# A change to a kernel

A Trainium2 kernel in Tile. Each change is traced through the code before it is run; then its result is given, and at the end why.

## The inputs

From the reference program:

~~~python
kernel_name = 'mk_xattn_seq_d4_seqx_r8_d3ba6f'
~~~

The reference program's inputs, by name, type and shape:

~~~text
x: float32 [32, 64, 256]
ctx_2048: float32 [32, 64, 256]
mask_1x1xSxS2_fc1: float32 [1, 1, 64, 64]
mask_Bx1xSxS2_ff1: float32 [32, 1, 64, 64]
mask_BxS2_bf1: bool [32, 64]
L0_xattn_ln1_s: float32 [256]
L0_xattn_ln1_b: float32 [256]
L0_xattn_w_qkv: float32 [256, 768]
L0_xattn_b_qkv: float32 [768]
L0_xattn_w_ao: float32 [256, 256]
L0_xattn_b_ao: float32 [256]
L0_xattn_ln2_s: float32 [256]
L0_xattn_ln2_b: float32 [256]
L0_xattn_w_q: float32 [256, 256]
L0_xattn_b_q: float32 [256]
L0_xattn_w_kv: float32 [256, 512]
L0_xattn_b_kv: float32 [512]
L0_xattn_w_co: float32 [256, 256]
L0_xattn_b_co: float32 [256]
L0_xattn_ln3_s: float32 [256]
L0_xattn_ln3_b: float32 [256]
L0_xattn_w1: float32 [256, 1024]
L0_xattn_b1: float32 [1024]
L0_xattn_w2: float32 [1024, 256]
L0_xattn_b2: float32 [256]
L1_xattn_ln1_w: float32 [256]
L1_xattn_ln1_b: float32 [256]
L1_xattn_ln2_w: float32 [256]
L1_xattn_ln2_b: float32 [256]
L1_xattn_maa_x: float32 [256]
L1_xattn_maa_w1: float32 [256, 160]
L1_xattn_maa_w2: float32 [5, 32, 256]
L1_xattn_maa_stack: float32 [1, 5, 256]
L1_xattn_time_decay: float32 [256]
L1_xattn_td_w1: float32 [256, 64]
L1_xattn_td_w2: float32 [64, 256]
L1_xattn_u: float32 [32, 8, 1]
L1_xattn_Wr: float32 [256, 256]
L1_xattn_Wk: float32 [256, 256]
L1_xattn_Wv: float32 [256, 256]
L1_xattn_Wg: float32 [256, 256]
L1_xattn_Wo: float32 [256, 256]
L1_xattn_gn_w: float32 [256]
L1_xattn_gn_b: float32 [256]
L1_xattn_ffn_maa_k: float32 [256]
L1_xattn_ffn_maa_r: float32 [256]
L1_xattn_Wfk: float32 [256, 256]
L1_xattn_Wfr: float32 [256, 256]
L1_xattn_Wfv: float32 [256, 256]
L2_xattn_ln1_scale: float32 [256]
L2_xattn_ln1_offset: float32 [256]
L2_xattn_wq1: float32 [256, 2048]
L2_xattn_bq1: float32 [2048]
L2_xattn_wk1: float32 [256, 2048]
L2_xattn_bk1: float32 [2048]
L2_xattn_wv1: float32 [256, 2048]
L2_xattn_bv1: float32 [2048]
L2_xattn_wo1: float32 [2048, 256]
L2_xattn_bo1: float32 [256]
L2_xattn_bias_k1: float32 [1, 1, 16, 128]
L2_xattn_bias_v1: float32 [1, 1, 16, 128]
L2_xattn_ln2_scale: float32 [256]
L2_xattn_ln2_offset: float32 [256]
L2_xattn_wq2: float32 [256, 2048]
L2_xattn_bq2: float32 [2048]
L2_xattn_wk2: float32 [256, 2048]
L2_xattn_bk2: float32 [2048]
L2_xattn_wv2: float32 [256, 2048]
L2_xattn_bv2: float32 [2048]
L2_xattn_wo2: float32 [2048, 256]
L2_xattn_bo2: float32 [256]
L2_xattn_bias_k2: float32 [1, 1, 16, 128]
L2_xattn_bias_v2: float32 [1, 1, 16, 128]
L2_xattn_ln_mlp_scale: float32 [256]
L2_xattn_ln_mlp_offset: float32 [256]
L2_xattn_w_fc1: float32 [256, 1024]
L2_xattn_b_fc1: float32 [1024]
L2_xattn_w_fc2: float32 [1024, 256]
L2_xattn_b_fc2: float32 [256]
L3_xattn_ln1_w: float32 [256]
L3_xattn_ln1_b: float32 [256]
L3_xattn_q_w: float32 [256, 256]
L3_xattn_q_b: float32 [256]
L3_xattn_k_w: float32 [256, 256]
L3_xattn_k_b: float32 [256]
L3_xattn_v_w: float32 [256, 256]
L3_xattn_v_b: float32 [256]
L3_xattn_cproj_w: float32 [256, 256]
L3_xattn_cproj_b: float32 [256]
L3_xattn_ln2_w: float32 [256]
L3_xattn_ln2_b: float32 [256]
L3_xattn_fc_w: float32 [256, 1024]
L3_xattn_fc_b: float32 [1024]
L3_xattn_proj_w: float32 [1024, 256]
L3_xattn_proj_b: float32 [256]
~~~

## The kernel

This version passes the check below.

~~~python
import math
from contextlib import ExitStack
import concourse.bass as bass
import concourse.tile as tile
from concourse import mybir
from concourse._compat import with_exitstack
F32 = mybir.dt.float32
U8 = mybir.dt.uint8
AF = mybir.ActivationFunctionType
ALU = mybir.AluOpType
AX = mybir.AxisListType
P = 128
B, S, D = 32, 64, 256
NT = B * S
G = 4
GT = NT // G
GB = B // G
NC = D // P
EPS = 1e-05
FMAX = 3.4028234663852886e38
WSLOT = 2048
C_ID, C_ONES, C_HB, C_HB8, C_SEL, C_GAT, C_M0, C_M1 = 0, 128, 256, 384, 512, 1536, 2560, 2561
C_N = 2562
VECS = [
    ("L0_xattn_ln1_s", 2), ("L0_xattn_ln1_b", 2), ("L0_xattn_b_qkv", 6), ("L0_xattn_b_ao", 2),
    ("L0_xattn_ln2_s", 2), ("L0_xattn_ln2_b", 2), ("L0_xattn_b_q", 2), ("L0_xattn_b_kv", 4),
    ("L0_xattn_b_co", 2), ("L0_xattn_ln3_s", 2), ("L0_xattn_ln3_b", 2), ("L0_xattn_b1", 8),
    ("L0_xattn_b2", 2),
    ("L1_xattn_ln1_w", 2), ("L1_xattn_ln1_b", 2), ("L1_xattn_ln2_w", 2), ("L1_xattn_ln2_b", 2),
    ("L1_xattn_maa_x", 2), ("L1_xattn_maa_stack", 10), ("L1_xattn_time_decay", 2),
    ("L1_xattn_u", 2), ("L1_xattn_gn_w", 2), ("L1_xattn_gn_b", 2), ("L1_xattn_ffn_maa_k", 2),
    ("L1_xattn_ffn_maa_r", 2),
    ("L2_xattn_ln1_scale", 2), ("L2_xattn_ln1_offset", 2), ("L2_xattn_bq1", 16),
    ("L2_xattn_bk1", 16), ("L2_xattn_bo1", 2), ("L2_xattn_bias_k1", 16), ("L2_xattn_bias_v1", 16),
    ("L2_xattn_ln2_scale", 2), ("L2_xattn_ln2_offset", 2), ("L2_xattn_bq2", 16),
    ("L2_xattn_bk2", 16), ("L2_xattn_bo2", 2), ("L2_xattn_bias_k2", 16), ("L2_xattn_bias_v2", 16),
    ("L2_xattn_ln_mlp_scale", 2), ("L2_xattn_ln_mlp_offset", 2), ("L2_xattn_b_fc1", 8),
    ("L2_xattn_b_fc2", 2),
    ("L3_xattn_ln1_w", 2), ("L3_xattn_ln1_b", 2), ("L3_xattn_q_b", 2), ("L3_xattn_k_b", 2),
    ("L3_xattn_v_b", 2), ("L3_xattn_cproj_b", 2), ("L3_xattn_ln2_w", 2), ("L3_xattn_ln2_b", 2),
    ("L3_xattn_fc_b", 8), ("L3_xattn_proj_b", 2),
]
VAT, _n = {}, 0
for _name, _c in VECS:
    VAT[_name] = _n
    _n += _c
NV = _n
L0A, L0B, L0C, L0D, L1A, L1B, L1C, L2A = 0, 1, 2, 3, 4, 5, 6, 7
L2F1, L2F2, L3A, L3B, L3C, NSLOT = 23, 24, 25, 26, 27, 28
@with_exitstack
def kernel_body(
    ctx: ExitStack,
    tc: tile.TileContext,
    xT: bass.AP,
    cT: bass.AP,
    s0: bass.AP,
    m_self: bass.AP,
    m_cross: bass.AP,
    m_key: bass.AP,
    vecs: bass.AP,
    vrow: bass.AP,
    wts: bass.AP,
    cst: bass.AP,
    out: bass.AP,
    upto: int = 4,
):
    nc = tc.nc
    V, A, PL, PE = nc.vector, nc.scalar, nc.gpsimd, nc.tensor
    cp = ctx.enter_context(tc.tile_pool(name="cp", bufs=1))
    xp = ctx.enter_context(tc.tile_pool(name="xp", bufs=1))
    wp = ctx.enter_context(tc.tile_pool(name="wp", bufs=5))
    lp = ctx.enter_context(tc.tile_pool(name="lp", bufs=2))
    ps1 = ctx.enter_context(tc.tile_pool(name="ps1", bufs=4, space=bass.MemoryType.PSUM))
    ps2 = ctx.enter_context(tc.tile_pool(name="ps2", bufs=2, space=bass.MemoryType.PSUM))
    def bank(name):
        return ps1.tile([P, 512], F32, tag="b1", name=name)
    def banks(name):
        return ps2.tile([P, 2, 512], F32, tag="b2", name=name)
    ct = cp.tile([P, C_N], F32, name="ct")
    nc.sync.dma_start(ct[:, :C_SEL], cst[:, :C_SEL])
    nc.sync.dma_start(ct[:, C_SEL:], cst[:, C_SEL:])
    vt = cp.tile([P, NV], F32, name="vt")
    nc.sync.dma_start(vt, vecs)
    eps = cp.tile([P, 1], F32, name="eps")
    V.memset(eps, EPS)
    ident = ct[:, C_ID : C_ID + P]
    ones = ct[:, C_ONES : C_ONES + P]
    hb = ct[:, C_HB : C_HB + P]
    hb8 = ct[:, C_HB8 : C_HB8 + P]
    m0 = ct[:, C_M0 : C_M0 + 1]
    m1 = ct[:, C_M1 : C_M1 + 1]
    def vec(name, i=0):
        at = VAT[name] + i
        return vt[:, at : at + 1]
    xs, cs = [], []
    for g in range(G):
        xg = xp.tile([P, NC, GT], F32, name=f"x{g}")
        nc.sync.dma_start(xg, xT[:, g])
        xs.append(xg)
        if g == 0:
            w_first = wp.tile([P, WSLOT], F32, tag="w", name="w_first")
            nc.sync.dma_start(w_first, wts[L0A])
    for g in range(G):
        cg = xp.tile([P, NC, GT], F32, name=f"c{g}")
        nc.gpsimd.dma_start(cg, cT[:, g])
        cs.append(cg)
    def slot(i):
        if i == L0A:
            return w_first
        w = wp.tile([P, WSLOT], F32, tag="w", name=f"w{i}")
        nc.sync.dma_start(w, wts[i])
        return w
    def linear(ps, w, at, n, m, y, k=NC, cols=P):
        for kc in range(k):
            o = at + kc * n + m * P
            PE.matmul(ps, w[:, o : o + cols], y[:, kc, :], start=(kc == 0), stop=(kc == k - 1))
    def norm(xg, mat, wname, bname, pool, nm, shared=True, y=None):
        xc = pool.tile([P, NC, GT], F32, tag="n_xc", name=f"xc_{nm}")
        sq = pool.tile([P, NC, GT], F32, tag="n_sq", name=f"sq_{nm}")
        if y is None:
            y = pool.tile([P, NC, GT], F32, tag="n_y", name=f"y_{nm}")
        if shared:
            mp = bank(f"mp_{nm}")
            for c in range(NC):
                PE.matmul(mp, mat, xg[:, c, :], start=(c == 0), stop=(c == NC - 1))
            V.tensor_tensor(xc, xg, mp.unsqueeze(1).to_broadcast([P, NC, GT]), ALU.subtract)
            A.activation(sq, xc, AF.Square)
            vp = bank(f"vp_{nm}")
            for c in range(NC):
                PE.matmul(vp, mat, sq[:, c, :], start=(c == 0), stop=(c == NC - 1))
            rs = pool.tile([P, GT], F32, tag="n_rs", name=f"rs_{nm}")
            A.activation(rs, vp, AF.Sqrt, bias=eps)
            V.reciprocal(rs, rs)
            PL.tensor_tensor(y, xc, rs.unsqueeze(1).to_broadcast([P, NC, GT]), ALU.mult)
        else:
            mp = banks(f"mp_{nm}")
            for c in range(NC):
                PE.matmul(mp[:, c, :], mat, xg[:, c, :], start=True, stop=True)
            V.tensor_tensor(xc, xg, mp, ALU.subtract)
            A.activation(sq, xc, AF.Square)
            vp = banks(f"vp_{nm}")
            for c in range(NC):
                PE.matmul(vp[:, c, :], mat, sq[:, c, :], start=True, stop=True)
            A.activation(sq, vp, AF.Sqrt, bias=eps)
            V.reciprocal(sq, sq)
            PL.tensor_tensor(y, xc, sq, ALU.mult)
        for c in range(NC):
            V.tensor_scalar(y[:, c, :], y[:, c, :], vec(wname, c), vec(bname, c), ALU.mult, ALU.add)
        return y
    def softmax(s, src, n, keys, pool, nm, scale=1.0):
        mx = pool.tile([P, n], F32, tag="sm_mx", name=f"mx_{nm}")
        V.tensor_reduce(mx, src, AX.X, ALU.max)
        mb = mx
        if len(src.shape) == 4:
            mb = mx.rearrange("p (a b) -> p a b", a=src.shape[1])
        to = s
        if len(src.shape) == 4:
            to = s.rearrange("p (a b) k -> p a b k", a=src.shape[1])
        V.tensor_tensor(to, src, mb.unsqueeze(len(mb.shape)).to_broadcast(list(src.shape)), ALU.subtract)
        A.activation(s, s, AF.Exp, scale=scale)
        sm = pool.tile([P, n], F32, tag="sm_sum", name=f"sm_{nm}")
        V.tensor_reduce(sm, s, AX.X, ALU.add)
        V.reciprocal(sm, sm)
        return sm
    def transposed(p, pool, nm):
        tp = bank(f"tp_{nm}")
        for bp in range(4):
            PE.transpose(tp[:, bp * P : (bp + 1) * P], p[:, 2 * bp : 2 * bp + 2, :], ident)
        pt = pool.tile([P, 4, P], F32, tag="pt", name=f"pt_{nm}")
        A.copy(pt.rearrange("p a b -> p (a b)"), tp)
        return pt
    def attn16(g, yq, ykv, wq, wk, wv, bq, bk, bv, masked, pool, nm):
        qb = pool.tile([P, NC, GB, 2, S], F32, tag="qb", name=f"qb_{nm}")
        kT = pool.tile([P, NC, GT], F32, tag="kT", name=f"kT_{nm}")
        v = pool.tile([P, 4, D], F32, tag="v", name=f"v_{nm}")
        oT = pool.tile([P, NC, GT], F32, tag="oT", name=f"oT_{nm}")
        for c in range(NC):
            qp = bank(f"qp_{nm}_{c}")
            linear(qp, wq[0], wq[1], wq[2], wq[3] + c, yq)
            qv = qp.rearrange("p (b q) -> p b q", b=GB)
            V.tensor_scalar(qb[:, c, :, 0, :], qv, bq[c], m0, ALU.add, ALU.mult)
            V.tensor_scalar(qb[:, c, :, 1, :], qv, bq[c], m1, ALU.add, ALU.mult)
            kp = bank(f"kp_{nm}_{c}")
            linear(kp, wk[0], wk[1], wk[2], wk[3] + c, ykv)
            A.activation(kT[:, c, :], kp, AF.Identity, bias=bk[c])
        for h in range(2):
            vp = bank(f"vp_{nm}_{h}")
            for i in range(2):
                bp = 2 * h + i
                for kc in range(NC):
                    o = wv[1] + kc * wv[2] + wv[3] * P
                    PE.matmul(
                        vp[:, i * D : (i + 1) * D], ykv[:, kc, bp * P : (bp + 1) * P],
                        wv[0][:, o : o + D], start=(kc == 0), stop=(kc == NC - 1),
                    )
            A.copy(v[:, 2 * h : 2 * h + 2, :].rearrange("p a d -> p (a d)"), vp)
        for c in range(NC):
            pv = banks(f"pv_{nm}_{c}")
            for r in range(4):
                pr = 4 * c + r
                rows = slice(32 * r, 32 * r + 32)
                sp = bank(f"sp_{nm}_{pr}")
                for b in range(GB):
                    PE.matmul(
                        sp[:, b * S : (b + 1) * S], qb[rows, c, b, :, :],
                        kT[rows, c, b * S : (b + 1) * S], start=True, stop=True,
                    )
                s = pool.tile([P, GB, S], F32, tag="s", name=f"s_{nm}_{pr}", bufs=4)
                masked(s, sp.rearrange("p (b k) -> p b k", b=GB))
                rc = softmax(s, s, GB, S, pool, f"{nm}_{pr}")
                PL.tensor_tensor(s, s, rc.unsqueeze(2).to_broadcast([P, GB, S]), ALU.mult)
                pt = transposed(s, pool, f"{nm}_{pr}")
                for b2 in range(2):
                    half = slice(64 * b2, 64 * b2 + 64)
                    for bp in range(4):
                        PE.matmul(
                            pv[rows, b2, bp * P : (bp + 1) * P], v[half, bp, 32 * pr : 32 * pr + 32],
                            pt[half, bp, :], start=True, stop=True,
                        )
            pvv = pv.rearrange("p a (b h q) -> p (a b) h q", h=2, q=S)
            t = pool.tile([P, GB, S], F32, tag="ot", name=f"ot_{nm}_{c}")
            V.tensor_scalar(t, pvv[:, :, 0, :], m0, bv[c], ALU.mult, ALU.add)
            ov = oT[:, c, :].rearrange("p (b a q) -> p b a q", a=2, q=S)
            for b2 in range(2):
                V.scalar_tensor_tensor(
                    ov[:, :, b2, :], pvv[:, 4 * b2 : 4 * b2 + 4, 1, :], m1,
                    t[:, 4 * b2 : 4 * b2 + 4, :], ALU.mult, ALU.add,
                )
        return oT
    def add_linear(xg, w, at, n, y, k, bias, nm):
        for m in range(NC):
            ps = bank(f"al_{nm}_{m}")
            linear(ps, w, at, n, m, y, k)
            if bias is None:
                V.tensor_tensor(xg[:, m, :], ps, xg[:, m, :], ALU.add)
            else:
                V.scalar_tensor_tensor(xg[:, m, :], ps, bias[m], xg[:, m, :], ALU.add, ALU.add)
    def mlp(xg, y, w1, w2, b1, b2, func, pool, nm):
        h = pool.tile([P, 8, GT], F32, tag="hm", name=f"hm_{nm}", bufs=1)
        for m in range(8):
            ps = bank(f"h_{nm}_{m}")
            linear(ps, w1, 0, 1024, m, y)
            A.activation(h[:, m, :], ps, func, bias=vec(b1, m))
        add_linear(xg, w2, 0, D, h, 8, [vec(b2, 0), vec(b2, 1)], nm)
    def cols(name, at=0):
        return [vec(name, at), vec(name, at + 1)]
    with ExitStack() as st:
        kp0 = st.enter_context(tc.tile_pool(name="kp0", bufs=1))
        p0 = st.enter_context(tc.tile_pool(name="p0", bufs=2))
        ms = kp0.tile([P, S], F32, name="ms")
        mc = kp0.tile([P, B, S], F32, name="mc")
        for h in range(2):
            nc.scalar.dma_start(ms[64 * h : 64 * h + 64, :], m_self)
            nc.gpsimd.dma_start(mc[64 * h : 64 * h + 64, :, :], m_cross)
        ns = kp0.tile([P, S], F32, name="ns")
        V.tensor_scalar(ns, ms, 10000.0, -10000.0, ALU.mult, ALU.add)
        V.tensor_scalar_mul(ms, ms, 0.25)
        ncr = kp0.tile([P, B, S], F32, name="ncr")
        V.tensor_scalar(ncr, mc, 10000.0, -10000.0, ALU.mult, ALU.add)
        V.tensor_scalar_mul(mc, mc, 0.25)
        wa, wb, wc, wd = slot(L0A), slot(L0B), slot(L0C), slot(L0D)
        for g in range(G):
            xg = xs[g]
            def mask_self(s, sp):
                V.tensor_tensor(s, sp, ms.unsqueeze(1).to_broadcast([P, GB, S]), ALU.mult)
                PL.tensor_tensor(s, s, ns.unsqueeze(1).to_broadcast([P, GB, S]), ALU.add)
            def mask_cross(s, sp, g=g):
                V.tensor_tensor(s, sp, mc[:, g * GB : (g + 1) * GB, :], ALU.mult)
                PL.tensor_tensor(s, s, ncr[:, g * GB : (g + 1) * GB, :], ALU.add)
            y = norm(xg, ones, "L0_xattn_ln1_s", "L0_xattn_ln1_b", lp, f"a{g}")
            bn = "L0_xattn_b_qkv"
            o = attn16(
                g, y, y, (wa, 0, 768, 0), (wa, 0, 768, 2), (wa, 0, 768, 4),
                cols(bn, 0), cols(bn, 2), cols(bn, 4), mask_self, p0, f"a{g}",
            )
            add_linear(xg, wa, 1536, D, o, NC, cols("L0_xattn_b_ao"), f"a{g}")
            y = norm(xg, ones, "L0_xattn_ln2_s", "L0_xattn_ln2_b", lp, f"b{g}")
            bn = "L0_xattn_b_kv"
            o = attn16(
                g, y, cs[g], (wb, 0, D, 0), (wb, 512, 512, 0), (wb, 512, 512, 2),
                cols("L0_xattn_b_q"), cols(bn, 0), cols(bn, 2), mask_cross, p0, f"b{g}",
            )
            add_linear(xg, wb, 1536, D, o, NC, cols("L0_xattn_b_co"), f"b{g}")
            y = norm(xg, ones, "L0_xattn_ln3_s", "L0_xattn_ln3_b", lp, f"c{g}")
            mlp(xg, y, wc, wd, "L0_xattn_b1", "L0_xattn_b2", AF.Gelu_apprx_tanh, p0, f"c{g}")
    if upto < 2:
        for g in range(G):
            nc.sync.dma_start(out[:, g], xs[g])
        return
    def bt(ap):
        return ap.rearrange("p (b t) -> p b t", b=GB)
    def cbt(ap):
        return ap.rearrange("p c (b t) -> p (c b) t", b=GB)
    def shift(sx, xa, cg, t):
        sv, xv = cbt(sx), cbt(xa)
        PL.tensor_tensor(sv[:, :, 1:], xv[:, :, :-1], xv[:, :, 1:], ALU.subtract)
        PL.tensor_tensor(sv[:, :, 0:1], cbt(cg)[:, :, t : t + 1], xv[:, :, 0:1], ALU.subtract)
    with tc.tile_pool(name="k1", bufs=1) as k1, tc.tile_pool(name="p1", bufs=1) as p1:
        s0t = k1.tile([P, NC, 8, B], F32, name="s0t")
        nc.scalar.dma_start(s0t, s0)
        wa, wb, wc = slot(L1A), slot(L1B), slot(L1C)
        for g in range(G):
            xg, cg = xs[g], cs[g]
            def big(tag, bufs=1, g=g):
                return p1.tile([P, NC, GT], F32, tag=tag, name=f"{tag}_{g}", bufs=bufs)
            xa = norm(xg, ones, "L1_xattn_ln1_w", "L1_xattn_ln1_b", lp, f"d{g}")
            sx = big("sx", 2)
            shift(sx, xa, cg, 1)
            xx = big("xm", 3)
            for c in range(NC):
                V.scalar_tensor_tensor(
                    xx[:, c, :], sx[:, c, :], vec("L1_xattn_maa_x", c), xa[:, c, :], ALU.mult, ALU.add
                )
            t5 = p1.tile([P, GT], F32, tag="t5", name=f"t5_{g}", bufs=2)
            t5b = p1.tile([32, GT], F32, tag="t5b", name=f"t5b_{g}", bufs=2)
            ps = bank(f"t5p_{g}")
            linear(ps, wa, 0, 160, 0, xx)
            A.activation(t5, ps, AF.Tanh)
            ps = bank(f"t5bp_{g}")
            linear(ps[:32, :], wa, 0, 160, 1, xx, cols=32)
            A.activation(t5b, ps[:32, :], AF.Tanh)
            def mixed(f, g=g, t5=t5, t5b=t5b, sx=sx, xa=xa):
                xm = p1.tile([P, NC, GT], F32, tag="xm", name=f"xm_{g}_{f}", bufs=3)
                for c in range(NC):
                    mp = bank(f"mp_{g}_{f}_{c}")
                    if f < 4:
                        rows = slice(32 * f, 32 * f + 32)
                        PE.matmul(mp, wa[rows, 448 + c * P : 448 + (c + 1) * P], t5[rows, :], start=True, stop=True)
                    else:
                        PE.matmul(mp, wa[:32, 704 + c * P : 704 + (c + 1) * P], t5b, start=True, stop=True)
                    V.scalar_tensor_tensor(
                        xm[:, c, :], mp, vec("L1_xattn_maa_stack", 2 * f + c), sx[:, c, :], ALU.add, ALU.mult
                    )
                PL.tensor_tensor(xm, xm, xa, ALU.add)
                return xm
            xw = mixed(1)
            dw = p1.tile([64, GT], F32, tag="dw", name=f"dw_{g}")
            ps = bank(f"dwp_{g}")
            linear(ps[:64, :], wa, 320, 64, 0, xw, cols=64)
            A.activation(dw, ps[:64, :], AF.Tanh)
            ws = big("ws")
            PL.memset(cbt(ws)[:, :, 0:1], 0.0)
            for c in range(NC):
                ps = bank(f"wp_{g}_{c}")
                PE.matmul(ps, wa[:64, 960 + c * P : 960 + (c + 1) * P], dw, start=True, stop=True)
                e = p1.tile([P, GT], F32, tag="e", name=f"e_{g}_{c}")
                A.activation(e, ps, AF.Exp, bias=vec("L1_xattn_time_decay", c))
                A.activation(bt(ws[:, c, :])[:, :, 1:], bt(e)[:, :, :-1], AF.Exp, scale=-1.0)
            k, v, r, gt = big("k"), big("v"), big("r"), big("gt")
            xk = mixed(0)
            for c in range(NC):
                ps = bank(f"kp1_{g}_{c}")
                linear(ps, wb, 0, D, c, xk)
                A.copy(k[:, c, :], ps)
            xv = mixed(2)
            for c in range(NC):
                ps = bank(f"vp1_{g}_{c}")
                linear(ps, wb, 512, D, c, xv)
                A.copy(v[:, c, :], ps)
            xr = mixed(3)
            for c in range(NC):
                ps = bank(f"rp1_{g}_{c}")
                linear(ps, wb, 1024, D, c, xr)
                A.copy(r[:, c, :], ps)
            xgt = mixed(4)
            for c in range(NC):
                ps = bank(f"gp1_{g}_{c}")
                linear(ps, wb, 1536, D, c, xgt)
                A.activation(gt[:, c, :], ps, AF.Silu)
            yo = big("yo")
            for c in range(NC):
                op = bank(f"op_{g}_{c}")
                for j in range(8):
                    vj = bank(f"vj_{g}_{c}_{j}")
                    PE.matmul(vj, ct[:, C_SEL + j * P : C_SEL + (j + 1) * P], v[:, c, :], start=True, stop=True)
                    a = p1.tile([P, GT], F32, tag="a", name=f"a_{g}_{c}_{j}", bufs=3)
                    PL.tensor_copy(bt(a)[:, :, 0:1], s0t[:, c, j, g * GB : (g + 1) * GB].unsqueeze(2))
                    V.tensor_tensor(
                        bt(a)[:, :, 1:], bt(vj)[:, :, :-1], bt(k[:, c, :])[:, :, :-1], ALU.mult
                    )
                    V.tensor_tensor_scan(a, ws[:, c, :], a, 0.0, ALU.mult, ALU.add)
                    PL.tensor_tensor(a, a, r[:, c, :], ALU.mult)
                    PE.matmul(op, ct[:, C_GAT + j * P : C_GAT + (j + 1) * P], a, start=(j == 0), stop=(j == 7))
                ruk = p1.tile([P, GT], F32, tag="ruk", name=f"ruk_{g}_{c}", bufs=2)
                V.scalar_tensor_tensor(ruk, r[:, c, :], vec("L1_xattn_u", c), k[:, c, :], ALU.mult, ALU.mult)
                bp = bank(f"bp_{g}_{c}")
                PE.matmul(bp, hb, ruk, start=True, stop=True)
                V.tensor_tensor(yo[:, c, :], bp, v[:, c, :], ALU.mult)
                V.tensor_tensor(yo[:, c, :], op, yo[:, c, :], ALU.add)
            og = norm(yo, hb8, "L1_xattn_gn_w", "L1_xattn_gn_b", lp, f"gn{g}", shared=False)
            PL.tensor_tensor(og, og, gt, ALU.mult)
            add_linear(xg, wc, 0, D, og, NC, None, f"d{g}")
            xa = norm(xg, ones, "L1_xattn_ln2_w", "L1_xattn_ln2_b", lp, f"e{g}")
            sx = big("sx", 2)
            shift(sx, xa, cg, 0)
            xk, xr = big("xm", 3), big("xm", 3)
            for c in range(NC):
                V.scalar_tensor_tensor(
                    xk[:, c, :], sx[:, c, :], vec("L1_xattn_ffn_maa_k", c), xa[:, c, :], ALU.mult, ALU.add
                )
                V.scalar_tensor_tensor(
                    xr[:, c, :], sx[:, c, :], vec("L1_xattn_ffn_maa_r", c), xa[:, c, :], ALU.mult, ALU.add
                )
            kk, rr = big("k"), big("r")
            for c in range(NC):
                ps = bank(f"kk_{g}_{c}")
                linear(ps, wc, 512, D, c, xk)
                A.activation(kk[:, c, :], ps, AF.Relu)
                ps = bank(f"rr_{g}_{c}")
                linear(ps, wc, 1024, D, c, xr)
                A.activation(rr[:, c, :], ps, AF.Sigmoid)
            PL.tensor_tensor(kk, kk, kk, ALU.mult)
            for c in range(NC):
                ps = bank(f"kv_{g}_{c}")
                linear(ps, wc, 1536, D, c, kk)
                V.tensor_tensor(rr[:, c, :], ps, rr[:, c, :], ALU.mult)
            PL.tensor_tensor(xg, xg, rr, ALU.add)
    if upto < 3:
        for g in range(G):
            nc.sync.dma_start(out[:, g], xs[g])
        return
    def bias_attn(a, qd, g, h, wqk, wvo, vb, pool):
        nm = f"{a}{qd}{g}"
        v = pool.tile([P, 4, 512], F32, tag="v2", name=f"v2_{nm}")
        for bp in range(4):
            ps = bank(f"v2p_{nm}_{bp}")
            for kc in range(NC):
                PE.matmul(
                    ps, cs[g][:, kc, bp * P : (bp + 1) * P], wvo[:, 512 * kc : 512 * kc + 512],
                    start=(kc == 0), stop=(kc == NC - 1),
                )
            V.tensor_tensor(v[:, bp, :], ps, vb, ALU.add)
        o = pool.tile([P, 4, GT], F32, tag="o2", name=f"o2_{nm}")
        for pp in range(2):
            q = pool.tile([P, 2, GT], F32, tag="q2", name=f"q2_{nm}_{pp}")
            k = pool.tile([P, 2, GB, S + 1], F32, tag="k2", name=f"k2_{nm}_{pp}")
            for h2 in range(2):
                hd = 4 * qd + 2 * pp + h2
                ps = bank(f"q2p_{nm}_{pp}_{h2}")
                linear(ps, wqk, 0, 512, 2 * pp + h2, h)
                A.activation(q[:, h2, :], ps, AF.Identity, bias=vec(f"L2_xattn_bq{a}", hd))
                ps = bank(f"k2p_{nm}_{pp}_{h2}")
                linear(ps, wqk, 1024, 512, 2 * pp + h2, cs[g])
                V.tensor_scalar_add(k[:, h2, :, :S], bt(ps), vec(f"L2_xattn_bk{a}", hd))
                PL.tensor_copy(
                    k[:, h2, :, S : S + 1],
                    vec(f"L2_xattn_bias_k{a}", hd).unsqueeze(1).to_broadcast([P, GB, 1]),
                )
            sp = banks(f"s2p_{nm}_{pp}")
            for b in range(GB):
                for h2 in range(2):
                    PE.matmul(
                        sp[64 * h2 : 64 * h2 + 64, b // 4, (b % 4) * (S + 1) : (b % 4 + 1) * (S + 1)],
                        q[:, h2, b * S : (b + 1) * S], k[:, h2, b, :], start=True, stop=True,
                    )
            s = pool.tile([P, GB, S + 1], F32, tag="s2", name=f"s2_{nm}_{pp}")
            src = sp[:, :, : 4 * (S + 1)].rearrange("p a (b k) -> p a b k", k=S + 1)
            rc = softmax(s, src, GB, S + 1, pool, f"{nm}_{pp}", scale=1.0 / math.sqrt(128.0))
            pn = pool.tile([P, GB, S], F32, tag="pn", name=f"pn_{nm}_{pp}")
            PL.tensor_tensor(pn, s[:, :, :S], rc.unsqueeze(2).to_broadcast([P, GB, S]), ALU.mult)
            pt = transposed(pn, pool, f"{nm}_{pp}")
            pv = [bank(f"pv2_{nm}_{pp}_{b2}") for b2 in range(2)]
            for h2 in range(2):
                hc = slice((2 * pp + h2) * P, (2 * pp + h2 + 1) * P)
                for bp in range(4):
                    for b2 in range(2):
                        half = slice(64 * b2, 64 * b2 + 64)
                        at = h2 * 256 + bp * S
                        PE.matmul(
                            pv[b2][:, at : at + S], v[half, bp, hc], pt[half, bp, h2 * S : (h2 + 1) * S],
                            start=True, stop=True,
                        )
            for h2 in range(2):
                hd = 4 * qd + 2 * pp + h2
                ov = o[:, 2 * pp + h2, :].rearrange("p (b a q) -> p b a q", a=2, q=S)
                bv = vec(f"L2_xattn_bias_v{a}", hd)
                src = [t[:, h2 * 256 : h2 * 256 + 256].rearrange("p (b q) -> p b q", q=S) for t in pv]
                A.activation(ov[:, :, 0, :], src[0], AF.Identity, bias=bv)
                V.tensor_scalar_add(ov[:, :, 1, :], src[1], bv)
        bo = cols(f"L2_xattn_bo{a}") if qd == 0 else None
        add_linear(xs[g], wvo, 1024, D, o, 4, bo, f"o2{nm}")
    for a in (1, 2):
        with tc.tile_pool(name=f"k2{a}", bufs=1) as k2, tc.tile_pool(name=f"p2{a}", bufs=2) as p2:
            hs = []
            for g in range(G):
                h = k2.tile([P, NC, GT], F32, name=f"h{a}{g}")
                norm(xs[g], ones, f"L2_xattn_ln{a}_scale", f"L2_xattn_ln{a}_offset", lp, f"f{a}{g}", y=h)
                hs.append(h)
            for qd in range(4):
                wqk = slot(L2A + 8 * (a - 1) + 2 * qd)
                wvo = slot(L2A + 8 * (a - 1) + 2 * qd + 1)
                at = slice(512 * qd, 512 * qd + 512)
                vb = p2.tile([P, 512], F32, tag="vb", name=f"vb_{a}_{qd}")
                vs = p2.tile([P, 512], F32, tag="vs", name=f"vs_{a}_{qd}")
                nc.sync.dma_start(vb, vrow[a - 1, 0:1, at].to_broadcast([P, 512]))
                nc.sync.dma_start(vs, vrow[a - 1, 1:2, at].to_broadcast([P, 512]))
                PL.tensor_tensor(vb, vb, vs, ALU.subtract)
                for g in range(G):
                    bias_attn(a, qd, g, hs[g], wqk, wvo, vb, p2)
    with tc.tile_pool(name="p2m", bufs=2) as p2:
        wa, wb = slot(L2F1), slot(L2F2)
        for g in range(G):
            y = norm(xs[g], ones, "L2_xattn_ln_mlp_scale", "L2_xattn_ln_mlp_offset", lp, f"h{g}")
            mlp(xs[g], y, wa, wb, "L2_xattn_b_fc1", "L2_xattn_b_fc2", AF.Gelu, p2, f"h{g}")
    if upto < 4:
        for g in range(G):
            nc.sync.dma_start(out[:, g], xs[g])
        return
    with tc.tile_pool(name="k3", bufs=1) as k3, tc.tile_pool(name="p3", bufs=2) as p3:
        mu = k3.tile([P, NT], U8, name="mu")
        nc.scalar.dma_start(mu, m_key.to_broadcast([P, NT]))
        mk = k3.tile([P, B, S], F32, name="mk")
        V.tensor_scalar(mk.rearrange("p b k -> p (b k)"), mu, 1.0, FMAX, ALU.subtract, ALU.mult)
        wa, wb, wc = slot(L3A), slot(L3B), slot(L3C)
        for g in range(G):
            xg = xs[g]
            def mask_keys(s, sp, g=g):
                V.scalar_tensor_tensor(s, sp, 0.25, mk[:, g * GB : (g + 1) * GB, :], ALU.mult, ALU.add)
            y = norm(xg, ones, "L3_xattn_ln1_w", "L3_xattn_ln1_b", lp, f"i{g}")
            o = attn16(
                g, y, cs[g], (wa, 0, D, 0), (wa, 512, D, 0), (wa, 1024, D, 0),
                cols("L3_xattn_q_b"), cols("L3_xattn_k_b"), cols("L3_xattn_v_b"), mask_keys, p3, f"i{g}",
            )
            add_linear(xg, wa, 1536, D, o, NC, cols("L3_xattn_cproj_b"), f"i{g}")
            y = norm(xg, ones, "L3_xattn_ln2_w", "L3_xattn_ln2_b", lp, f"j{g}")
            mlp(xg, y, wb, wc, "L3_xattn_fc_b", "L3_xattn_proj_b", AF.Gelu_apprx_tanh, p3, f"j{g}")
            nc.sync.dma_start(out[:, g], xg)
def _constants():
    import numpy as np
    c = np.zeros((P, C_N), np.float32)
    i = np.arange(P)
    head = i // 8
    same = head[:, None] == head[None, :]
    c[:, C_ID : C_ID + P] = np.eye(P)
    c[:, C_ONES : C_ONES + P] = 1.0 / D
    c[:, C_HB : C_HB + P] = same
    c[:, C_HB8 : C_HB8 + P] = same / 8.0
    for j in range(8):
        sel = same & ((i % 8) == j)[:, None]
        c[:, C_SEL + j * P : C_SEL + (j + 1) * P] = sel
        c[:, C_GAT + j * P : C_GAT + (j + 1) * P] = sel.T
    c[:, C_M0] = (i // 16) % 2 == 0
    c[:, C_M1] = (i // 16) % 2 == 1
    return c
def _layout(inputs):
    import numpy as np
    f = {k: np.asarray(v) for k, v in inputs.items()}
    def rows(w):
        return w.reshape(-1, P, w.shape[1]).transpose(1, 0, 2).reshape(P, -1)
    def tall(w):
        return np.concatenate([w, np.zeros((P - w.shape[0], w.shape[1]), w.dtype)], 0)
    def slot(*parts):
        w = np.concatenate(parts, 1)
        return np.concatenate([w, np.zeros((P, WSLOT - w.shape[1]), w.dtype)], 1)
    l0 = {k[9:]: v for k, v in f.items() if k.startswith("L0_xattn_")}
    l1 = {k[9:]: v for k, v in f.items() if k.startswith("L1_xattn_")}
    l2 = {k[9:]: v for k, v in f.items() if k.startswith("L2_xattn_")}
    l3 = {k[9:]: v for k, v in f.items() if k.startswith("L3_xattn_")}
    w2 = l1["maa_w2"]
    slots = [
        slot(rows(l0["w_qkv"]), rows(l0["w_ao"])),
        slot(rows(l0["w_q"]), rows(l0["w_kv"]), rows(l0["w_co"])),
        slot(rows(l0["w1"])),
        slot(rows(l0["w2"])),
        slot(rows(l1["maa_w1"]), rows(l1["td_w1"]), w2[:4].reshape(P, D), tall(w2[4]), tall(l1["td_w2"])),
        slot(*(rows(l1[n].T) for n in ("Wk", "Wv", "Wr", "Wg"))),
        slot(*(rows(l1[n].T) for n in ("Wo", "Wfk", "Wfr", "Wfv"))),
    ]
    for a in "12":
        for q in range(4):
            at = slice(512 * q, 512 * q + 512)
            slots.append(slot(rows(l2["wq" + a][:, at]), rows(l2["wk" + a][:, at])))
            slots.append(slot(rows(l2["wv" + a][:, at]), rows(l2["wo" + a][at])))
    slots += [
        slot(rows(l2["w_fc1"])),
        slot(rows(l2["w_fc2"])),
        slot(*(rows(l3[n]) for n in ("q_w", "k_w", "v_w", "cproj_w"))),
        slot(rows(l3["fc_w"])),
        slot(rows(l3["proj_w"])),
    ]
    def feature_major(x):
        return x.reshape(G, GT, NC, P).transpose(3, 0, 2, 1)
    ctx = f["ctx_2048"]
    arrays = {
        "xT": feature_major(f["x"]),
        "cT": feature_major(ctx),
        "s0": ctx[:, 2:10].reshape(B, NC, P, 8).transpose(2, 1, 3, 0),
        "m_self": f["mask_1x1xSxS2_fc1"].reshape(S, S),
        "m_cross": f["mask_Bx1xSxS2_ff1"].reshape(B, S, S).transpose(1, 0, 2),
        "m_key": np.ascontiguousarray(f["mask_BxS2_bf1"]).view(np.uint8).reshape(1, NT),
        "vecs": np.concatenate([f[n].reshape(-1, P).T for n, _ in VECS], 1),
        "vrow": np.stack([np.stack([l2[f"b{v}"].reshape(-1), l2[f"bias_v{a}"].reshape(-1)]) for a, v in (("1", "v1"), ("2", "v2"))]),
        "wts": np.stack(slots),
        "cst": _constants(),
    }
    return {k: np.ascontiguousarray(v) for k, v in arrays.items()}
def build(arrays, upto=4):
    import concourse.bacc as bacc
    nc = bacc.Bacc("TRN2", target_bir_lowering=False, num_devices=1)
    args = [
        nc.dram_tensor(f"in_{n}", a.shape, mybir.dt.from_np(a.dtype), kind="ExternalInput").ap()
        for n, a in arrays.items()
    ]
    args.append(nc.dram_tensor("out_0", (P, G, NC, GT), F32, kind="ExternalOutput").ap())
    with tile.TileContext(nc) as tc:
        kernel_body(tc, *args, upto=upto)
    return nc
def kernel(**inputs):
    from concourse.bass_utils import run_bass_kernel_spmd
    arrays = _layout(inputs)
    nc = build(arrays)
    r = run_bass_kernel_spmd(nc, [{f"in_{n}": a for n, a in arrays.items()}], core_ids=[0])
    got = r.results[0]["out_0"]
    return got.transpose(1, 3, 2, 0).reshape(B, S, D)
~~~

## The check

Each version is built for the chip and then run in the instruction-level simulator with its race detector on. The run must end, and the outputs must be finite and agree with the reference within bounds. A version can fail by a data race, a semaphore race, a deadlock, NaN or inf, wrong values, a read of memory that it has not written, or a refusal by the build. The simulator fills memory that was never written with NaN and refuses most reads of bytes that still belong to an earlier tile. Tile gives a tile its slot at its first write; tiles of one tag take their slots in the order in which the code first writes them, while other ready work may be reordered; a deadlock over slots is found when the kernel is built.

## Change 1, to the kernel above

~~~diff
--- before.py
+++ after.py
@@ -162,6 +162,16 @@
         V.tensor_reduce(sm, s, AX.X, ALU.add)
         V.reciprocal(sm, sm)
         return sm
+    def interleave(parts, lag, most=2):
+        parts, going, turn = list(parts), [], lag
+        while parts or going:
+            if parts and len(going) < most and (turn >= lag or not going):
+                going.append(parts.pop(0))
+                turn = 0
+            turn += 1
+            for p in list(going):
+                if next(p, True):
+                    going.remove(p)
     def transposed(p, pool, nm):
         tp = bank(f"tp_{nm}")
         for bp in range(4):
@@ -183,6 +193,7 @@
             kp = bank(f"kp_{nm}_{c}")
             linear(kp, wk[0], wk[1], wk[2], wk[3] + c, ykv)
             A.activation(kT[:, c, :], kp, AF.Identity, bias=bk[c])
+            yield
         for h in range(2):
             vp = bank(f"vp_{nm}_{h}")
             for i in range(2):
@@ -194,29 +205,31 @@
                         wv[0][:, o : o + D], start=(kc == 0), stop=(kc == NC - 1),
                     )
             A.copy(v[:, 2 * h : 2 * h + 2, :].rearrange("p a d -> p (a d)"), vp)
-        for c in range(NC):
-            pv = banks(f"pv_{nm}_{c}")
-            for r in range(4):
-                pr = 4 * c + r
-                rows = slice(32 * r, 32 * r + 32)
-                sp = bank(f"sp_{nm}_{pr}")
-                for b in range(GB):
+        yield
+        def weights(pr):
+            c, rows = pr // 4, slice(32 * (pr % 4), 32 * (pr % 4) + 32)
+            sp = bank(f"sp_{nm}_{pr}")
+            for b in range(GB):
+                PE.matmul(
+                    sp[:, b * S : (b + 1) * S], qb[rows, c, b, :, :],
+                    kT[rows, c, b * S : (b + 1) * S], start=True, stop=True,
+                )
+            s = pool.tile([P, GB, S], F32, tag="s", name=f"s_{nm}_{pr}", bufs=6)
+            masked(s, sp.rearrange("p (b k) -> p b k", b=GB))
+            rc = softmax(s, s, GB, S, pool, f"{nm}_{pr}")
+            PL.tensor_tensor(s, s, rc.unsqueeze(2).to_broadcast([P, GB, S]), ALU.mult)
+            return s
+        def gathered(pr, s, pv):
+            rows = slice(32 * (pr % 4), 32 * (pr % 4) + 32)
+            pt = transposed(s, pool, f"{nm}_{pr}")
+            for b2 in range(2):
+                half = slice(64 * b2, 64 * b2 + 64)
+                for bp in range(4):
                     PE.matmul(
-                        sp[:, b * S : (b + 1) * S], qb[rows, c, b, :, :],
-                        kT[rows, c, b * S : (b + 1) * S], start=True, stop=True,
+                        pv[rows, b2, bp * P : (bp + 1) * P], v[half, bp, 32 * pr : 32 * pr + 32],
+                        pt[half, bp, :], start=True, stop=True,
                     )
-                s = pool.tile([P, GB, S], F32, tag="s", name=f"s_{nm}_{pr}", bufs=4)
-                masked(s, sp.rearrange("p (b k) -> p b k", b=GB))
-                rc = softmax(s, s, GB, S, pool, f"{nm}_{pr}")
-                PL.tensor_tensor(s, s, rc.unsqueeze(2).to_broadcast([P, GB, S]), ALU.mult)
-                pt = transposed(s, pool, f"{nm}_{pr}")
-                for b2 in range(2):
-                    half = slice(64 * b2, 64 * b2 + 64)
-                    for bp in range(4):
-                        PE.matmul(
-                            pv[rows, b2, bp * P : (bp + 1) * P], v[half, bp, 32 * pr : 32 * pr + 32],
-                            pt[half, bp, :], start=True, stop=True,
-                        )
+        def own(c, pv):
             pvv = pv.rearrange("p a (b h q) -> p (a b) h q", h=2, q=S)
             t = pool.tile([P, GB, S], F32, tag="ot", name=f"ot_{nm}_{c}")
             V.tensor_scalar(t, pvv[:, :, 0, :], m0, bv[c], ALU.mult, ALU.add)
@@ -226,6 +239,17 @@
                     ov[:, :, b2, :], pvv[:, 4 * b2 : 4 * b2 + 4, 1, :], m1,
                     t[:, 4 * b2 : 4 * b2 + 4, :], ALU.mult, ALU.add,
                 )
+        ahead = [weights(0), weights(1)]
+        yield
+        for pr in range(8):
+            if pr + 2 < 8:
+                ahead.append(weights(pr + 2))
+            if pr % 4 == 0:
+                pv = banks(f"pv_{nm}_{pr}")
+            gathered(pr, ahead.pop(0), pv)
+            if pr % 4 == 3:
+                own(pr // 4, pv)
+            yield
         return oT
     def add_linear(xg, w, at, n, y, k, bias, nm):
         for m in range(NC):
@@ -241,6 +265,8 @@
             ps = bank(f"h_{nm}_{m}")
             linear(ps, w1, 0, 1024, m, y)
             A.activation(h[:, m, :], ps, func, bias=vec(b1, m))
+            if m % 2:
+                yield
         add_linear(xg, w2, 0, D, h, 8, [vec(b2, 0), vec(b2, 1)], nm)
     def cols(name, at=0):
         return [vec(name, at), vec(name, at + 1)]
@@ -259,30 +285,33 @@
         V.tensor_scalar(ncr, mc, 10000.0, -10000.0, ALU.mult, ALU.add)
         V.tensor_scalar_mul(mc, mc, 0.25)
         wa, wb, wc, wd = slot(L0A), slot(L0B), slot(L0C), slot(L0D)
-        for g in range(G):
+        def layer0(g):
             xg = xs[g]
             def mask_self(s, sp):
                 V.tensor_tensor(s, sp, ms.unsqueeze(1).to_broadcast([P, GB, S]), ALU.mult)
                 PL.tensor_tensor(s, s, ns.unsqueeze(1).to_broadcast([P, GB, S]), ALU.add)
-            def mask_cross(s, sp, g=g):
+            def mask_cross(s, sp):
                 V.tensor_tensor(s, sp, mc[:, g * GB : (g + 1) * GB, :], ALU.mult)
                 PL.tensor_tensor(s, s, ncr[:, g * GB : (g + 1) * GB, :], ALU.add)
             y = norm(xg, ones, "L0_xattn_ln1_s", "L0_xattn_ln1_b", lp, f"a{g}")
             bn = "L0_xattn_b_qkv"
-            o = attn16(
+            o = yield from attn16(
                 g, y, y, (wa, 0, 768, 0), (wa, 0, 768, 2), (wa, 0, 768, 4),
                 cols(bn, 0), cols(bn, 2), cols(bn, 4), mask_self, p0, f"a{g}",
             )
             add_linear(xg, wa, 1536, D, o, NC, cols("L0_xattn_b_ao"), f"a{g}")
+            yield
             y = norm(xg, ones, "L0_xattn_ln2_s", "L0_xattn_ln2_b", lp, f"b{g}")
             bn = "L0_xattn_b_kv"
-            o = attn16(
+            o = yield from attn16(
                 g, y, cs[g], (wb, 0, D, 0), (wb, 512, 512, 0), (wb, 512, 512, 2),
                 cols("L0_xattn_b_q"), cols(bn, 0), cols(bn, 2), mask_cross, p0, f"b{g}",
             )
             add_linear(xg, wb, 1536, D, o, NC, cols("L0_xattn_b_co"), f"b{g}")
+            yield
             y = norm(xg, ones, "L0_xattn_ln3_s", "L0_xattn_ln3_b", lp, f"c{g}")
-            mlp(xg, y, wc, wd, "L0_xattn_b1", "L0_xattn_b2", AF.Gelu_apprx_tanh, p0, f"c{g}")
+            yield from mlp(xg, y, wc, wd, "L0_xattn_b1", "L0_xattn_b2", AF.Gelu_apprx_tanh, p0, f"c{g}")
+        interleave([layer0(g) for g in range(G)], 14)
     if upto < 2:
         for g in range(G):
             nc.sync.dma_start(out[:, g], xs[g])
@@ -295,32 +324,32 @@
         sv, xv = cbt(sx), cbt(xa)
         PL.tensor_tensor(sv[:, :, 1:], xv[:, :, :-1], xv[:, :, 1:], ALU.subtract)
         PL.tensor_tensor(sv[:, :, 0:1], cbt(cg)[:, :, t : t + 1], xv[:, :, 0:1], ALU.subtract)
-    with tc.tile_pool(name="k1", bufs=1) as k1, tc.tile_pool(name="p1", bufs=1) as p1:
+    with tc.tile_pool(name="k1", bufs=1) as k1, tc.tile_pool(name="p1", bufs=2) as p1:
         s0t = k1.tile([P, NC, 8, B], F32, name="s0t")
         nc.scalar.dma_start(s0t, s0)
         wa, wb, wc = slot(L1A), slot(L1B), slot(L1C)
-        for g in range(G):
+        def layer1(g):
             xg, cg = xs[g], cs[g]
-            def big(tag, bufs=1, g=g):
+            def big(tag, bufs=2):
                 return p1.tile([P, NC, GT], F32, tag=tag, name=f"{tag}_{g}", bufs=bufs)
             xa = norm(xg, ones, "L1_xattn_ln1_w", "L1_xattn_ln1_b", lp, f"d{g}")
-            sx = big("sx", 2)
+            sx = big("sx")
             shift(sx, xa, cg, 1)
-            xx = big("xm", 3)
+            xx = big("xm", 4)
             for c in range(NC):
                 V.scalar_tensor_tensor(
                     xx[:, c, :], sx[:, c, :], vec("L1_xattn_maa_x", c), xa[:, c, :], ALU.mult, ALU.add
                 )
-            t5 = p1.tile([P, GT], F32, tag="t5", name=f"t5_{g}", bufs=2)
-            t5b = p1.tile([32, GT], F32, tag="t5b", name=f"t5b_{g}", bufs=2)
+            t5 = p1.tile([P, GT], F32, tag="t5", name=f"t5_{g}")
+            t5b = p1.tile([32, GT], F32, tag="t5b", name=f"t5b_{g}")
             ps = bank(f"t5p_{g}")
             linear(ps, wa, 0, 160, 0, xx)
             A.activation(t5, ps, AF.Tanh)
             ps = bank(f"t5bp_{g}")
             linear(ps[:32, :], wa, 0, 160, 1, xx, cols=32)
             A.activation(t5b, ps[:32, :], AF.Tanh)
-            def mixed(f, g=g, t5=t5, t5b=t5b, sx=sx, xa=xa):
-                xm = p1.tile([P, NC, GT], F32, tag="xm", name=f"xm_{g}_{f}", bufs=3)
+            def mixed(f):
+                xm = p1.tile([P, NC, GT], F32, tag="xm", name=f"xm_{g}_{f}", bufs=4)
                 for c in range(NC):
                     mp = bank(f"mp_{g}_{f}_{c}")
                     if f < 4:
@@ -333,6 +362,7 @@
                     )
                 PL.tensor_tensor(xm, xm, xa, ALU.add)
                 return xm
+            yield
             xw = mixed(1)
             dw = p1.tile([64, GT], F32, tag="dw", name=f"dw_{g}")
             ps = bank(f"dwp_{g}")
@@ -347,27 +377,31 @@
                 A.activation(e, ps, AF.Exp, bias=vec("L1_xattn_time_decay", c))
                 A.activation(bt(ws[:, c, :])[:, :, 1:], bt(e)[:, :, :-1], AF.Exp, scale=-1.0)
             k, v, r, gt = big("k"), big("v"), big("r"), big("gt")
+            yield
             xk = mixed(0)
             for c in range(NC):
                 ps = bank(f"kp1_{g}_{c}")
                 linear(ps, wb, 0, D, c, xk)
                 A.copy(k[:, c, :], ps)
+            yield
             xv = mixed(2)
             for c in range(NC):
                 ps = bank(f"vp1_{g}_{c}")
                 linear(ps, wb, 512, D, c, xv)
                 A.copy(v[:, c, :], ps)
+            yield
             xr = mixed(3)
             for c in range(NC):
                 ps = bank(f"rp1_{g}_{c}")
                 linear(ps, wb, 1024, D, c, xr)
                 A.copy(r[:, c, :], ps)
+            yield
             xgt = mixed(4)
             for c in range(NC):
                 ps = bank(f"gp1_{g}_{c}")
                 linear(ps, wb, 1536, D, c, xgt)
                 A.activation(gt[:, c, :], ps, AF.Silu)
-            yo = big("yo")
+            yield
             for c in range(NC):
                 op = bank(f"op_{g}_{c}")
                 for j in range(8):
@@ -381,19 +415,21 @@
                     V.tensor_tensor_scan(a, ws[:, c, :], a, 0.0, ALU.mult, ALU.add)
                     PL.tensor_tensor(a, a, r[:, c, :], ALU.mult)
                     PE.matmul(op, ct[:, C_GAT + j * P : C_GAT + (j + 1) * P], a, start=(j == 0), stop=(j == 7))
-                ruk = p1.tile([P, GT], F32, tag="ruk", name=f"ruk_{g}_{c}", bufs=2)
+                    yield
+                ruk = p1.tile([P, GT], F32, tag="ruk", name=f"ruk_{g}_{c}")
                 V.scalar_tensor_tensor(ruk, r[:, c, :], vec("L1_xattn_u", c), k[:, c, :], ALU.mult, ALU.mult)
                 bp = bank(f"bp_{g}_{c}")
                 PE.matmul(bp, hb, ruk, start=True, stop=True)
-                V.tensor_tensor(yo[:, c, :], bp, v[:, c, :], ALU.mult)
-                V.tensor_tensor(yo[:, c, :], op, yo[:, c, :], ALU.add)
-            og = norm(yo, hb8, "L1_xattn_gn_w", "L1_xattn_gn_b", lp, f"gn{g}", shared=False)
+                V.tensor_tensor(v[:, c, :], bp, v[:, c, :], ALU.mult)
+                V.tensor_tensor(v[:, c, :], op, v[:, c, :], ALU.add)
+            og = norm(v, hb8, "L1_xattn_gn_w", "L1_xattn_gn_b", lp, f"gn{g}", shared=False)
             PL.tensor_tensor(og, og, gt, ALU.mult)
             add_linear(xg, wc, 0, D, og, NC, None, f"d{g}")
+            yield
             xa = norm(xg, ones, "L1_xattn_ln2_w", "L1_xattn_ln2_b", lp, f"e{g}")
-            sx = big("sx", 2)
+            sx = big("sx")
             shift(sx, xa, cg, 0)
-            xk, xr = big("xm", 3), big("xm", 3)
+            xk, xr = big("xm", 4), big("xm", 4)
             for c in range(NC):
                 V.scalar_tensor_tensor(
                     xk[:, c, :], sx[:, c, :], vec("L1_xattn_ffn_maa_k", c), xa[:, c, :], ALU.mult, ALU.add
@@ -401,6 +437,7 @@
                 V.scalar_tensor_tensor(
                     xr[:, c, :], sx[:, c, :], vec("L1_xattn_ffn_maa_r", c), xa[:, c, :], ALU.mult, ALU.add
                 )
+            yield
             kk, rr = big("k"), big("r")
             for c in range(NC):
                 ps = bank(f"kk_{g}_{c}")
@@ -415,6 +452,7 @@
                 linear(ps, wc, 1536, D, c, kk)
                 V.tensor_tensor(rr[:, c, :], ps, rr[:, c, :], ALU.mult)
             PL.tensor_tensor(xg, xg, rr, ALU.add)
+        interleave([layer1(g) for g in range(G)], 12)
     if upto < 3:
         for g in range(G):
             nc.sync.dma_start(out[:, g], xs[g])
@@ -501,7 +539,8 @@
         wa, wb = slot(L2F1), slot(L2F2)
         for g in range(G):
             y = norm(xs[g], ones, "L2_xattn_ln_mlp_scale", "L2_xattn_ln_mlp_offset", lp, f"h{g}")
-            mlp(xs[g], y, wa, wb, "L2_xattn_b_fc1", "L2_xattn_b_fc2", AF.Gelu, p2, f"h{g}")
+            for _ in mlp(xs[g], y, wa, wb, "L2_xattn_b_fc1", "L2_xattn_b_fc2", AF.Gelu, p2, f"h{g}"):
+                pass
     if upto < 4:
         for g in range(G):
             nc.sync.dma_start(out[:, g], xs[g])
@@ -512,19 +551,21 @@
         mk = k3.tile([P, B, S], F32, name="mk")
         V.tensor_scalar(mk.rearrange("p b k -> p (b k)"), mu, 1.0, FMAX, ALU.subtract, ALU.mult)
         wa, wb, wc = slot(L3A), slot(L3B), slot(L3C)
-        for g in range(G):
+        def layer3(g):
             xg = xs[g]
-            def mask_keys(s, sp, g=g):
+            def mask_keys(s, sp):
                 V.scalar_tensor_tensor(s, sp, 0.25, mk[:, g * GB : (g + 1) * GB, :], ALU.mult, ALU.add)
             y = norm(xg, ones, "L3_xattn_ln1_w", "L3_xattn_ln1_b", lp, f"i{g}")
-            o = attn16(
+            o = yield from attn16(
                 g, y, cs[g], (wa, 0, D, 0), (wa, 512, D, 0), (wa, 1024, D, 0),
                 cols("L3_xattn_q_b"), cols("L3_xattn_k_b"), cols("L3_xattn_v_b"), mask_keys, p3, f"i{g}",
             )
             add_linear(xg, wa, 1536, D, o, NC, cols("L3_xattn_cproj_b"), f"i{g}")
+            yield
             y = norm(xg, ones, "L3_xattn_ln2_w", "L3_xattn_ln2_b", lp, f"j{g}")
-            mlp(xg, y, wb, wc, "L3_xattn_fc_b", "L3_xattn_proj_b", AF.Gelu_apprx_tanh, p3, f"j{g}")
+            yield from mlp(xg, y, wb, wc, "L3_xattn_fc_b", "L3_xattn_proj_b", AF.Gelu_apprx_tanh, p3, f"j{g}")
             nc.sync.dma_start(out[:, g], xg)
+        interleave([layer3(g) for g in range(G)], 8)
 def _constants():
     import numpy as np
     c = np.zeros((P, C_N), np.float32)
~~~

### Trace

1. Diff in order.
- `interleave`: a Python driver that steps generators, at most two at a time.
- `attn16`: becomes a generator. `weights(pr)` writes `sp` (tag b1) and `s` (bufs 4 to 6), `gathered` writes `pt` and `pv` (tag b2), and `own` writes `ot` and `oT`. Weights run two pairs ahead.
- `mlp`: yields after each odd m while holding `hm` (bufs=1).
- Layer 0: `layer0(g)`, lag 14.
- Layer 1: `p1` default bufs 1 to 2; `xm` 3 to 4; tag `yo` removed, with `v` overwritten instead; yields added; lag 12.
- L2 MLP: the generator is drained with a plain loop.
- Layer 3: `layer3(g)`, lag 8.

2. Driver. `next(p, True)` gives None at a yield, so the part stays; at exhaustion it gives True and the part is removed. With turn = lag, part 0 starts in round 1. `turn` becomes 0, then 1 in that round, so part 1 starts in round 1 + lag. A third waits for `len(going) < most`. `o = yield from attn16(...)` receives `return oT`. `for _ in mlp(...)` drains the L2 call. No call of either generator is left bare, so no body is silently skipped.

3. Closures. Do `wa, wb, wc` get rebound under a running generator? Each `interleave` exhausts its parts before the next assignment, and inside its `with`, so the pools are still open. g is a parameter of `layer0`, `layer1` and `layer3`, so the masks and `big` see the right group. `mixed(f)` reads `t5`, `t5b`, `sx` and `xa` of its own frame. Its last call, `mixed(4)`, comes before `xa` and `sx` are rebound.

4. `attn16` indices. `ahead` begins as [0, 1]. At pr=0, weights(2) is added, `pv` is made and s0 is popped. At pr=3, weights(5) is added, s3 popped, and `own(0, pv)` runs. At pr=4 a new `pv` is made. At pr=6 nothing is added and s6 is popped; at pr=7, s7 is popped and `own(1, pv)` runs. `rows` is 32*(pr%4) and c is pr//4, as before. `v[half, bp, 32 * pr : ...]` keeps the full pair index. All four row strips of `pv` are written before `own` reads it.

5. Could tag s deadlock? One part holds two `s` tiles at a yield and three at its peak, before the oldest is read by the transposes. Two parts give 3 + 2 = 5, and bufs is 6. Every needed release precedes the new tile in code order, so no cycle forms.

6. Tag b2, bufs 2. Each part holds one `pv` across yields; `pv_0` is last read in `own(0)` before `pv_4` is first written. Two parts hold two. The norms of layers 0 and 3 use `bank`, not `banks`, so no third request arises. In layer 1 only the `gn` norm uses b2, with no yield inside it.

7. Tag hm, bufs 1, held over four yields: can two parts be in `mlp` together? In layer 3, attn16 has 2 + 1 + 1 + 8 = 12 yields, then one after `add_linear`, so hm spans resumptions 14 to 18. Part 0 starts in round 1: rounds 14–18. Part 1 starts in 9: 22–26. Part 2 starts in 19, after part 0 leaves: 32–36. Part 3 starts in 27: 40–44. In layer 0, hm spans resumptions 27–31; starts at 1, 15, 32, 46 give 27–31, 41–45, 58–62, 72–76. Rounds are disjoint in both, so hm never needs a second slot.

8. Other two-slot tags. `qb`, `kT`, `v` and `oT`: one per part, and the next call in the same part writes after the last read of the former. `n_y`: y is dead after the projections, or after the eight `hm` columns; in layer 1, `xa` is dead after `mixed(4)`, before `og` is written, and `og` is dead after `add_linear`. That is one per part, two in all. `n_xc`, `n_sq`, `n_rs`, `sm_mx`, `sm_sum`, `pt`, `ot` live between yields only.

9. Tag b1, four banks, in layer 1. `op` is held across eight yields, one per part, so at most two banks. The remaining two rotate among `vj`, `bp`, `ps`, `mp` and `vp`, each read out without needing a later bank. At j=0, `vj` is written before `op`; with the other part's `op` held, that is three. This closes with a bank to spare. The accumulation from `start=(j == 0)` to `stop=(j == 7)` owns its bank, so the other part's `start=True` matmuls clear bits elsewhere; the Trainium skill on PSUM confines that clear to the output's 2 KiB bank.

10. Layer 1 SBUF tags. `xm` with 4: the mixes live within a step, and `xk`, `xr` of the channel mix cross one yield, so two parts reach four at most. `sx`, `ws`, `gt`, `k`, `r`: one per part; `kk` and `rr` come after the last reads of `k` and `r`. `a` has three slots and is consumed by `op`'s matmul before the yield.

11. `v` in place of `yo`. `V.tensor_tensor(v[:, c, :], bp, v[:, c, :], ALU.mult)` overwrites column c after its eight `vj` matmuls. Column 1 is untouched while c=0 is finished. The output coincides with its input, and there is one PSUM tensor input in this line and in the `op` line, as the PSUM page requires of VectorE. `norm(v, hb8, ...)` then reads both finished columns. Values match the former `yo`.

12. Row tiles. `sp` takes K=32 matmuls from one row strip only, one bank per pr. `pv[rows, b2, ...]` takes half b2, and b2 is its own bank, so different row tiles never write one bank together, whichever part they come from. Reuse of a bank waits on the tile's release.

13. Space. ct 10248 padded to 10272, vt 250×4 padded to 1024, eps 32: 11328. xp 32768, wp 40960, lp 28672. Base 113728.
Layer 1: sx 8192, xm 16384, t5 4096, t5b 4096, dw 4096, ws 8192, e 4096, k/v/r/gt 32768, a 6144, ruk 4096 = 92160; s0t 2048. Total 207936.
Layer 0: kp0 16896; qb 16384, kT 8192, v 8192, oT 8192, s 12288, sums 128, pt 4096, ot 4096, hm 16384 = 77952. Total 208576.
The SBUF page gives about 208 KiB usable, so both fit, by about 4,200 bytes at the least. Layer 3: 113728 + 10240 + 77952 = 201920. PSUM is 4 + 2×2 = 8 banks, unchanged.

14. Weights tag w, bufs 5. Layer 0 holds four; `slot(L1A)` takes the fifth, and L1B and L1C wait for layer 0's last reads, which need no later weight. In layer 3 the output store of a finished group sits on the sync queue after all weight loads. No cycle.

15. Weighing. No fault was found. The riskiest accesses are the bufs=1 `hm`, closed by the lags 14 and 8, and the `op` banks held over yields, closed by at most two of four. The smallest margin is space in layer 0, about 4,200 bytes. The forecast is a pass.

Verdict before the run: it passes the check (chance of passing: 87 in 100).

### Result

The version passed the check.

## Why change 1 passed

A near version deadlocked:

~~~text
DeadlockException: Deadlock detected!
Tile ws_1_3448 (needed by I-3449, InstMemset from kernel.py::372) is waiting for a slot of tag 'ws' of pool 'p1' (bufs=1); all of that tag's slots are held by ws_0_3256.
Tile w9_5415 (needed by I-5416, InstDMACopy from kernel.py::111) is waiting for a slot of tag 'w' of pool 'wp' (bufs=5); all of that tag's slots are held by w4_3204, w5_3206, w6_3208, w7_4678, w8_4680.
Tile e_1_1_3457 (needed by I-3458, InstActivation from kernel.py::377) is waiting for a slot of tag 'e' of pool 'p1' (bufs=1); all of that tag's slots are held by e_1_0_3452.
[cut]
~~~

From that version to this one (the hunks that bear on the fault; 3 others are left out):

~~~diff
--- before.py
+++ after.py
@@ -325,5 +325,5 @@
         PL.tensor_tensor(sv[:, :, 1:], xv[:, :, :-1], xv[:, :, 1:], ALU.subtract)
         PL.tensor_tensor(sv[:, :, 0:1], cbt(cg)[:, :, t : t + 1], xv[:, :, 0:1], ALU.subtract)
-    with tc.tile_pool(name="k1", bufs=1) as k1, tc.tile_pool(name="p1", bufs=1) as p1:
+    with tc.tile_pool(name="k1", bufs=1) as k1, tc.tile_pool(name="p1", bufs=2) as p1:
         s0t = k1.tile([P, NC, 8, B], F32, name="s0t")
         nc.scalar.dma_start(s0t, s0)
@@ -331,16 +331,16 @@
         def layer1(g):
             xg, cg = xs[g], cs[g]
-            def big(tag, bufs=1):
+            def big(tag, bufs=2):
                 return p1.tile([P, NC, GT], F32, tag=tag, name=f"{tag}_{g}", bufs=bufs)
             xa = norm(xg, ones, "L1_xattn_ln1_w", "L1_xattn_ln1_b", lp, f"d{g}")
-            sx = big("sx", 2)
+            sx = big("sx")
             shift(sx, xa, cg, 1)
-            xx = big("xm", 3)
+            xx = big("xm", 4)
             for c in range(NC):
                 V.scalar_tensor_tensor(
                     xx[:, c, :], sx[:, c, :], vec("L1_xattn_maa_x", c), xa[:, c, :], ALU.mult, ALU.add
                 )
-            t5 = p1.tile([P, GT], F32, tag="t5", name=f"t5_{g}", bufs=2)
-            t5b = p1.tile([32, GT], F32, tag="t5b", name=f"t5b_{g}", bufs=2)
+            t5 = p1.tile([P, GT], F32, tag="t5", name=f"t5_{g}")
+            t5b = p1.tile([32, GT], F32, tag="t5b", name=f"t5b_{g}")
             ps = bank(f"t5p_{g}")
             linear(ps, wa, 0, 160, 0, xx)
~~~

The place most easily broken is layer 1, where `interleave([layer1(g) for g in range(G)], 12)` runs two groups at once while each holds tiles across yields.

Part 0 starts in round 1 and part 1 in round 13. `ws` is written in a part's second resumption, so `ws_1` is first written in round 14. Part 0 takes its sixteen j steps in rounds 7 to 22, and `ws_0` is read by every `V.tensor_tensor_scan` there. Two `ws` tiles are therefore alive at once. `def big(tag, bufs=2)` gives each part its own slot.

The near version has `def big(tag, bufs=1)`, and its message says so: `ws_1_3448` waits at the `InstMemset` while `ws_0_3256` holds the only slot. The deciding rule is stated in the check above: tiles of one tag are first written in code order. Part 0's remaining scans need `vj` banks that the code writes after b1 banks of part 1. Likely, part 1's stalled b1 banks close the cycle.

The `e` line follows. `e_1_0_3452` is read by the activation that writes `ws_1`, so it is not released and `e_1_1_3457` waits under pool `bufs=1`. `w9_5415` waits because layer 1's weights are never released.

In the original kernel a plain `for g in range(G)` protected single slots: all of group 0's reads preceded group 1's first write.

On a chip. No chip run of this version is shown, and a pass in the simulator leaves that open.

The trace in hindsight. The forecast was right. Step 10 decided it: "`sx`, `ws`, `gt`, `k`, `r`: one per part", against two parts and two slots. The near run confirms that this is the tight count for `ws`.

The recount agrees on 18 resumptions per part in layer 3 and 31 in layer 0, on at most five `s` tiles of six, and on totals of 207936, 208576 and 201920 bytes.

Step 10 does not name `e`, whose writes and reads stay within one step. Step 15 ranked `hm` and the `op` banks as riskiest, while the near version broke on `ws`. The pass settles the margin of about 4,200 bytes in the build.

To carry over. When a sequential loop over groups becomes interleaved generators, list every tile alive across a yield and check that its tag has a slot for each tile that the generators in flight hold at once. Check also that no single-slot tile of one part must wait for reads the other part issues later.
